# A change to a kernel

A Trainium2 kernel in raw Bass. Each change is traced through the code before it is run; then its result is given, and at the end why.

## The inputs

From the reference program:

~~~python
kernel_name = 'mk_early_fusion_d2_tok_img1024_r4_f9e221'
~~~

The reference program's inputs, by name, type and shape:

~~~text
x: float32 [64, 3, 96, 96]
txt: float32 [64, 32, 256]
L0_tok_W: float32 [256, 768]
L0_tok_b: float32 [256]
L0_tok_cls_token: float32 [1, 1, 256]
L0_tok_pos_embed: float32 [1, 37, 256]
L0_attn_Wk: float32 [256, 256]
L0_attn_bk: float32 [256]
L0_attn_Wq: float32 [256, 256]
L0_attn_bq: float32 [256]
L0_attn_Wv: float32 [256, 256]
L0_attn_bv: float32 [256]
L0_attn_Wp: float32 [256, 256]
L0_attn_bp: float32 [256]
L0_ffn_W1: float32 [1024, 256]
L0_ffn_b1: float32 [1024]
L0_ffn_W2: float32 [256, 1024]
L0_ffn_b2: float32 [256]
L1_attn_B_w: float32 [128, 256]
L1_attn_C_w: float32 [256, 128]
L1_attn_log_A: float32 [128]
L1_attn_D_param: float32 [256]
L1_ffn_router_w: float32 [256, 8]
L1_ffn_w0_kernel: float32 [8, 256, 1368]
L1_ffn_w1_kernel: float32 [8, 256, 1368]
L1_ffn_wo_kernel: float32 [8, 1368, 256]
~~~

## The kernel

This version passes the check below. Parts that the changes do not touch are left out, as marked.

~~~python
from contextlib import ExitStack
import concourse.bass as bass
from concourse import mybir
F32 = mybir.dt.float32
F32R = mybir.dt.float32r
BF16 = mybir.dt.bfloat16
U32 = mybir.dt.uint32
ALU = mybir.AluOpType
ACT = mybir.ActivationFunctionType
AX = mybir.AxisListType.X
P = 128
B = 64
NPATCH = 36
NTXT = 32
L = 1 + NPATCH + NTXT
D = 256
KD = D // P
NTOK = B * L
SEQ = 4
T = SEQ * L
NCH = B // SEQ
TT = 92
TPC = T // TT
NTILE = NTOK // TT
G = 8
TPG = NTILE // G
GSEQ = B // G
PD = 768
KP = PD // P
GP = GSEQ * NPATCH
F = 1024
KF = F // P
NS = 128
E = 8
# ... lines 35 to 37 left out
NH = len(HT)
# ... lines 39 to 47 left out
QEPS = 1e-5
SCALE = float(D) ** -0.5
MASKED = -1e30
ROUND = 12582912.0
# ... lines 52 to 55 left out
def fixed(c):
    return isinstance(c, int)
def fusion_kernel(nc, patches, txt, cls, pos0, pos, tok_b, w_patch, w_k, w_q, w_vT, w_p, b_k, b_q, b_v, b_p,
# ... lines 59 to 61 left out
    with ctx:
        def sem(name):
            return ctx.enter_context(nc.semaphore(name))
        def sbuf(stack, name, shape, dt=F32):
            return stack.enter_context(nc.sbuf_tensor(name, shape, dt))
        xrows = nc.dram_tensor("xrows", (NROW, ROW), F32).ap()
        idt = sbuf(ctx, "idt", [P, P])
        wst = sbuf(ctx, "wst", [P, 2 * KD, H])
        wost = sbuf(ctx, "wost", [P, NH, D])
        pre = ExitStack()
        h = sbuf(pre, "h", [TT, NTILE, D])
        xt = sbuf(pre, "xt", [TT, TPC, D])
        xhi = [sbuf(pre, f"xhi{u}", [P, KD, T], F32R) for u in range(2)]
        xlo = [sbuf(pre, f"xlo{u}", [P, KD, T], F32R) for u in range(2)]
        oT = sbuf(pre, "oT", [P, KD, T])
        st = sbuf(pre, "st", [TT, TPC, 6])
        mv = sbuf(pre, "mv", [TT, TPC, 2])
        ve = sbuf(pre, "ve", [TT, TPC])
        rstd = sbuf(pre, "rstd", [TT, TPC])
# ... lines 81 to 86 stand in the diff
        clo = sbuf(pre, "clo", [P, D], F32R)
        dmat = sbuf(pre, "dmat", [P, KD, P])
        dhi = sbuf(pre, "dhi", [P, KD, P], F32R)
        dlo = sbuf(pre, "dlo", [P, KD, P], F32R)
        at = sbuf(pre, "at", [P, L])
        lat = sbuf(pre, "lat", [P, 1])
        dpt = sbuf(pre, "dpt", [P, KD])
        bkt = sbuf(pre, "bkt", [P, KD])
        bqt = sbuf(pre, "bqt", [P, KD])
        bvt = sbuf(pre, "bvt", [P, KD])
# ... lines 97 to 100 left out
        gsum = sbuf(pre, "gsum", [P, 2])
        gam = sbuf(pre, "gam", [P, 2])
        ginv = sbuf(pre, "ginv", [P, 2])
# ... lines 104 to 106 left out
        upf = sbuf(pre, "upf", [TT, TT])
        up = sbuf(pre, "up", [TT, TT], BF16)
        ones = sbuf(pre, "ones", [TT, TT], BF16)
        tno = sbuf(pre, "tno", [TT, NTILE])
        layers = ExitStack()
        w1st = sbuf(layers, "w1st", [P, KD, F])
        w1q = sbuf(layers, "w1q", [P, KD, F], F32R)
        w2q = sbuf(layers, "w2q", [P, KF, D], F32R)
        khi = sbuf(layers, "khi", [P, KD, D], F32R)
        klo = sbuf(layers, "klo", [P, KD, D], F32R)
        qhi = sbuf(layers, "qhi", [P, KD, D], F32R)
        qlo = sbuf(layers, "qlo", [P, KD, D], F32R)
        vhi = sbuf(layers, "vhi", [P, KD, D], F32R)
        vlo = sbuf(layers, "vlo", [P, KD, D], F32R)
        bvx = sbuf(layers, "bvx", [P, KD, L])
        bvp = sbuf(layers, "bvp", [L, D])
        cosT = sbuf(layers, "cosT", [P, L])
        sinT = sbuf(layers, "sinT", [P, KD, L])
# ... lines 125 to 131 left out
        wplo = sbuf(embed_, "wplo", [P, KP, D], F32R)
        posb = sbuf(embed_, "posb", [P, KD, NPATCH])
        clst = sbuf(embed_, "clst", [P, KD])
        pos0t = sbuf(embed_, "pos0t", [P, KD])
        tokbt = sbuf(embed_, "tokbt", [P, KD])
# ... lines 137 to 143 stand in the diff
        vp = [sbuf(layers, f"vp{u}", [L, SEQ, D]) for u in range(2)]
        wm = sbuf(layers, "wm", [L, T])
        wa = sbuf(layers, "wa", [L, T])
        we = sbuf(layers, "we", [L, T])
        wl = sbuf(layers, "wl", [L, T])
# ... lines 149 to 154 left out
        shi = [sbuf(pre, f"shi{u}", [P, T], F32R) for u in range(2)]
        slo = [sbuf(pre, f"slo{u}", [P, T], F32R) for u in range(2)]
# ... lines 157 to 191 left out
        def psum(name):
            return ctx.enter_context(nc.psum_tensor(name, [P, 1024], F32))
        X, O, S, R = psum("X"), psum("O"), psum("S"), psum("R")
        def banks(t, n, m=P):
            return t[0:m, :].rearrange("p (k n) -> p k n", k=2)[:, :, 0:n]
# ... lines 197 to 206 stand in the diff
        lg_ps lg_taken tno_done rt rt_act rt_pe scattered xz_done
        w_load wo_load w_hi w_lo wo_hi wo_lo row0 row1 row2 gx_ps gx_hi gx_lo meta
        up_ps gl_done hm_done mhi_done mlo_done y_ps y_sb added settled""".split()
        s = {n: sem(n) for n in names}
        patch_loaded, txt_loaded, row_loaded = [s["patch0"], s["patch1"]], [s["txt0"], s["txt1"]], [s["row0"], s["row1"], s["row2"]]
# ... lines 212 to 223 stand in the diff
        def pipeline(e, body, first, end):
            for c in range(first):
                body(c, c % 2, c // 2)
            with e.Fori(first // 2, NCH // 2 - 1) as i:
                body(i * 2, 0, i)
# ... lines 229 to 231 left out
        def live(c, lag):
            return not fixed(c) or 0 <= c - lag < NCH
        def live_group(i, lag):
            return not fixed(i) or 0 <= i - lag < G
        def tiles(a, c, n=TPC):
            return a[:, c * n:(c + 1) * n, :] if fixed(c) else a[:, bass.ds(c * n, n), :]
        N_FIRST, N_LOADED = 6, 24
# ... lines 239 to 243 left out
        k_st, q_st, v_st, p_st = (wst_view(KD * D, KP * D + i * KD * D, KD) for i in range(4))
        c_st = wflat[:, 3584:3584 + D]
        b_st = wst_view(KD * NS, 3840, KD)
        w2_st = oflat[:, 0:KF * D].rearrange("p (k n) -> p k n", k=KF)
# ... lines 248 to 251 left out
        before = S[0:TT, 640:640 + TPG * 2 * E].rearrange("p (t e) -> p t e", e=2 * E)
# ... lines 253 to 256 left out
        def load_expert(sp, e):
# ... lines 258 to 261 left out
            full = NH - 1
# ... lines 263 to 275 left out
        def _(sp):
            for dst, src in ((idt[:], ident), (wst_view(1536, 0, KP), w_patch), (clst[:], cls), (pos0t[:], pos0),
                             (posb[:], pos), (tokbt[:], tok_b)):
                sp.dma_start(dst, src).then_inc(s["first_loaded"], 16)
            for g in range(2):
                sp.dma_start(pst[g][:], patches[g]).then_inc(patch_loaded[g], 16)
                sp.dma_start(tst[g], txt[g]).then_inc(txt_loaded[g], 16)
# ... lines 283 to 287 left out
            ):
                sp.dma_start(dst, src).then_inc(s["loaded"], 16)
            sp.dma_start(rev[:], revno).then_inc(s["loaded"], 16)
            sp.dma_start(upf[:], upper).then_inc(s["loaded"], 16)
            sp.dma_start(tno[:], tokno).then_inc(s["loaded"], 16)
            with sp.Fori(1, G // 2) as i:
                for u in range(2):
                    one = bass.ds(i * 2 + u, 1)
                    sp.wait_ge(s["elo_done"], i * 2 + (u - 1))
                    sp.dma_start(pst[u][:], patches[one].rearrange("a p b n -> (a p) b n")).then_inc(patch_loaded[u], 16)
                    sp.wait_ge(s["e_txt"], i * 2 + (u - 1))
                    sp.dma_start(tst[u], txt[one].rearrange("a p k b n -> (a p) k b n")).then_inc(txt_loaded[u], 16)
            sp.wait_ge(s["zero_ready"], 2)
            sp.dma_start(xrows.rearrange("(p a) n -> p a n", p=P),
# ... lines 302 to 307 stand in the diff
                sp.dma_start(out.rearrange("(t p) n -> p t n", p=TT)[:, bass.ds(c * TPC, TPC), :],
                             tiles(h, c)).then_inc(s["h_out"], 16)
            sp.wait_ge(s["scattered"], 16 * 2 * NTILE)
            sp.wait_ge(s["h_out"], 16 * NCH)
            for j in range(NJ):
                load_rows(sp, 0, j)
            with sp.Fori(0, E - 1) as e:
                sp.wait_ge(s["w_lo"], e * NH + NH)
                sp.wait_ge(s["wo_lo"], e * NH + NH)
                load_expert(sp, e + 1)
                for j in range(NJ):
                    sp.wait_ge(s["gx_ps"], e * NJ + j + 1)
                    sp.wait_ge(s["meta"], e * NJ + j + 1)
                    load_rows(sp, e + 1, j)
            sp.wait_ge(s["h_out"], 16 * NCH)
            sp.wait_ge(s["added"], 16 * ST * NJ * E)
        def ln_stats(dve, n, c):
# ... lines 325 to 330 stand in the diff
                i = nc.vector.bn_aggr(mv[:, t, :], st[:, t, :])
            i.then_inc(s["mv_done"], 1)
# ... lines 333 to 340 stand in the diff
                dve.wait_ge(s["xT_done"], n)
            for t in range(TPC):
                i = nc.vector.tensor_scalar(xt[:, t, :], tiles(h, c)[:, t, :], mv[:, t, 0:1], rstd[:, t:t + 1],
                                            ALU.subtract, ALU.mult)
            i.then_inc(s["xn_done"], 1)
        def ln_transpose(pe, n):
            pe.wait_ge(s["xn_done"], n + 1)
            for t in range(TPC):
                for k in range(KD):
                    i = nc.tensor.transpose(banks(X, T)[:, k, t * TT:(t + 1) * TT], xt[:, t, k * P:(k + 1) * P],
                                            idt[0:TT, 0:TT])
            i.then_inc(s["xT_done"], 1)
        def ln_hi(act, n, u):
            act.wait_ge(s["xT_done"], n + 1)
            nc.scalar.activation(xhi[u][:], banks(X, T), ACT.Copy).then_inc(s["hi_done"], 1)
        def ln_lo(dve, n, u):
            dve.wait_ge(s["hi_done"], n + 1)
            nc.vector.tensor_tensor(xlo[u][:], banks(X, T), xhi[u][:].bitcast(F32), ALU.subtract).then_inc(s["lo_done"], 1)
        def add_back(dve, r, c):
            dve.wait_ge(s["res_tr"], r + 1)
            nc.vector.tensor_tensor(tiles(h, c), tiles(h, c), tok3(X), ALU.add).then_inc(s["res_added"], 1)
        def back_transpose(pe, r, n):
            pe.wait_ge(s["res_sb"], r + 1)
            pe.wait_ge(s["lo_done"], n + 1)
# ... lines 365 to 368 left out
        def mm3(o, ahi, alo, xh, xl, start, stop):
            nc.tensor.matmul(o, ahi, xh, start=start, stop=False)
            nc.tensor.matmul(o, ahi, xl, start=False, stop=False)
            return nc.tensor.matmul(o, alo, xh, start=False, stop=stop)
        @block.tensor
        def _(pe):
# ... lines 375 to 388 left out
            def embed(g, u, first, last):
# ... lines 390 to 412 left out
            nc.tensor.matmul(R[:, 512:514], onesf[:], gsum[:], start=True, stop=True).then_inc(s["set_pe"], 1)
# ... lines 414 to 474 left out
            def ffn(c, u, first, last):
                n = c + NCH
                pe.wait_ge(s["lo_done"], n + 1)
                for f in range(KF):
                    if f >= 4 or not first:
                        pe.wait_ge(s["f_relu"], c * KF + f - 3)
# ... lines 481 to 486 left out
                    if f == 1:
                        pe.wait_ge(s["res_added"], NCH if fixed(c) and c < 2 else NCH + c - 2)
# ... lines 489 to 495 left out
                if last:
                    for f in range(KF):
                        down(c, f)
                        if f == 0:
                            pe.wait_ge(s["res_added"], NCH + c - 1)
# ... lines 501 to 506 stand in the diff
                pe.wait_ge(s["res_sb"], 2 * NCH + c)
                for m in range(KD):
                    ms = slice(m * P, (m + 1) * P)
                    o = banks(O, T)[:, m, :]
                    mm3(o, chi[:, ms], clo[:, ms], shi[u][:], slo[u][:], True, False)
                    i = mm3(o, dhi[:, m, :], dlo[:, m, :], xhi[u][:, m, :], xlo[u][:, m, :], False, True)
                i.then_inc(s["so_ps"], 1)
            def router_transpose(c):
                pe.wait_ge(s["rxn_done"], c + 1)
                if not (fixed(c) and c == 0):
                    pe.wait_ge(s["rx_done"], c)
                for t in range(TPC):
                    for k in range(KD):
                        i = nc.tensor.transpose(banks(R, T)[:, k, t * TT:(t + 1) * TT], rxt[:, t, k * P:(k + 1) * P],
# ... lines 521 to 531 left out
            def count_tokens(g):
                pe.wait_ge(s["rt"], g * RT_ALL + RT_CHOICES)
                nc.tensor.matmul(before, up[:], m16[:], start=True, stop=False)
                for t in range(TPG - 1):
                    n = TPG - 1 - t
                    nc.tensor.matmul(before[:, t + 1:, :], ones[:], m16[:, t:t + 1, :].to_broadcast([TT, n, 2 * E]),
                                     start=False, stop=t == TPG - 2)
                for t in range(TPG):
                    i = nc.tensor.matmul(counts, ones[:], m16[:, t, 0:E], start=t == 0, stop=t == TPG - 1)
# ... lines 541 to 546 stand in the diff
                        pe.wait_ge(s["s_scan"], c)
                    for k in range(KD):
                        i = mm3(state_ps, bhi[:, k, :], blo[:, k, :], xhi[u][:, k, :], xlo[u][:, k, :],
                                k == 0, k == KD - 1)
                    i.then_inc(s["s_ps"], 1)
                if live(c, 1):
                    ssm_out(c - 1, 1 - u)
                if u == 1 and live_group(half, ROUTE // 2):
# ... lines 555 to 563 stand in the diff
                    back_transpose(pe, 2 * NCH + c - 2, n + 1 if live(c, -1) else 3 * NCH - 1)
                if live(c, 3):
                    router_transpose(c - 3)
                if live(c, 4):
                    if u == 1 and live_group(half, ROUTE // 2):
                        pe.wait_ge(s["rt"], (half - ROUTE // 2) * RT_ALL + RT_TAKEN)
                    logits(c - 4, u)
            pipeline(pe, ssm, ROUTE, END)
            def gx_transpose(e, j, first):
                pe.wait_ge(row_loaded[j], e * 32 + 32)
                if not first:
                    pe.wait_ge(s["gx_lo"], e * NJ + j)
                n = CHUNKS[j][1]
                for t, (a0, a) in enumerate(slot_tiles(n)):
# ... lines 578 to 581 left out
            pe.wait_ge(s["rt"], G * RT_ALL)
            pe.sem_inc(s["y_ps"], 1)
            gx_transpose(0, 0, True)
            def expert(e, last):
                for j, (_, n) in enumerate(CHUNKS):
                    q = e * NJ + j
                    pe.wait_ge(s["gx_lo"], q + 1)
                    for i, (h0, hn) in enumerate(HT):
# ... lines 590 to 592 left out
                        for w in range(2):
                            for k in range(KD):
                                ins = mm3(banks((S, R)[i % 2], n, hn)[:, w, :], whi[:, w * KD + k, h0:h0 + hn],
                                          wlo[:, w * KD + k, h0:h0 + hn], gxhi[j][:, k, 0:n], gxlo[j][:, k, 0:n],
                                          k == 0, k == KD - 1)
                        ins.then_inc(s["up_ps"], 1)
# ... lines 599 to 602 left out
                    for t, (a0, a) in enumerate(slot_tiles(n)):
                        pe.wait_ge(s["y_sb"], q * ST + (ST, ST - 1, ST + 1)[t])
                        o = O[0:a, (t % 2) * 512:(t % 2) * 512 + D]
                        for i, (h0, hn) in enumerate(HT):
# ... lines 607 to 613 left out
                            ins = nc.tensor.matmul(o, ll, wohi[0:hn, i, :], start=False, stop=i == NH - 1)
                        ins.then_inc(s["y_ps"], 1)
# ... lines 616 to 619 left out
        def _(act):
            act.preload_act_table_set("natural_log_exp_and_others")
            act.wait_ge(s["first_loaded"], 16 * N_FIRST)
            nc.scalar.activation(wphi[:], wp_st, ACT.Copy).then_inc(s["wp_hi"], 1)
            def embed_out(g):
                for c, src in enumerate((X, O)):
                    act.wait_ge(s["e_tr"], g * 2 + c + 1)
                    nc.scalar.activation(tiles(h, g * 2 + c), tok3(src), ACT.Copy).then_inc(s["e_h"], 1)
            def embed(g, u, first, last):
                act.wait_ge(patch_loaded[u], (g - u) * 8 + 16 if not fixed(g) else 16 * (g // 2 + 1))
                if not (fixed(g) and g < 2):
                    act.wait_ge(s["e_ps"], g - 1)
                nc.scalar.activation(ehi[u][:], pst[u][:], ACT.Copy).then_inc(s["ehi_done"], 1)
                if not (fixed(g) and g < 2):
                    embed_out(g - 2)
# ... lines 635 to 652 stand in the diff
                if not (fixed(r) and r == 0):
                    act.wait_ge(s["res_tr"], r)
                if bias is None:
                    i = nc.scalar.activation(oT[:], banks(O, T), ACT.Copy)
# ... lines 657 to 660 left out
            def attention(c, u, first, last):
                for z, src, bias, ps_done, z_done, rot in (
                        (zk, S, bkt, s["k_ps"], s["zk_done"], s["kR_done"]), (zq, R, bqt, s["q_ps"], s["zq_done"], s["qR_done"])):
                    act.wait_ge(ps_done, c + 1)
                    if not first:
                        act.wait_ge(rot, c)
                    for m in range(KD):
                        i = nc.scalar.activation(z[:, m, :], banks(src, T)[:, m, :], ACT.Identity, bias=bias[:, m:m + 1])
                    i.then_inc(z_done, 1)
# ... lines 670 to 675 stand in the diff
                nc.scalar.activation(wa[:], wm[:], ACT.Abs).then_inc(s["wa_done"], 1)
                act.wait_ge(s["wa_done"], c + 1)
                nc.scalar.activation(we[:], wa[:], ACT.Exp, scale=-1.0).then_inc(s["we_done"], 1)
                act.wait_ge(s["we_done"], c + 1)
                nc.scalar.activation(wl[:], we[:], ACT.Ln, bias=1.0).then_inc(s["wl_done"], 1)
# ... lines 681 to 683 left out
            def ffn(c, u, first, last):
# ... lines 685 to 687 left out
                for f in range(KF):
                    act.wait_ge(s["f_ps"], c * KF + f + 1)
                    if f >= 4 or not first:
                        act.wait_ge(s["f_split"], c * KF + f - 3)
                    nc.scalar.activation(rf[f % 4][:], quarter[f % 4][:, 0:T], ACT.Relu, bias=b1t[:, f:f + 1])
                    if not first:
                        act.wait_ge(s["f_down"], (c - 1) * KF + f + 1)
                    nc.scalar.activation(hhi[:, f, :], quarter[f % 4][:, 0:T], ACT.Relu,
                                         bias=b1t[:, f:f + 1]).then_inc(s["f_relu"], 1)
                    if f == 1:
                        ln_hi(act, n + 1, 1 - u)
                if last:
                    result(NCH + c - 1, s["f_down"], c * KF, b2t)
                    result(NCH + c, s["f_down"], (c + 1) * KF, b2t)
# ... lines 702 to 714 stand in the diff
                        act.wait_ge(s["lg_ps"], c - 5)
                    nc.scalar.activation(xf[u][:], banks(R, T), ACT.Copy).then_inc(s["rx_done"], 1)
                if live(c, 1):
                    result(2 * NCH + c - 1, s["so_ps"], c, None)
                if u == 0 and live_group(half, ROUTE // 2):
                    g = half - ROUTE // 2
                    act.wait_ge(s["rt"], g * RT_ALL + 2)
                    nc.scalar.activation(r8[1][:], r8[0][:], ACT.Exp).then_inc(s["rt_act"], 1)
                if live(c, 3):
                    act.wait_ge(s["rnb_done"], c - 2)
                    if not (fixed(c) and c == 3):
                        act.wait_ge(s["rxT_done"], c - 3)
                    for dst, done in ((rxt[:], s["rxn_done"]), (tiles(rows, c - 3)[:, :, 0:D], s["rows_done"])):
                        for t in range(TPC):
# ... lines 729 to 734 stand in the diff
                nc.scalar.activation(whi[:, :, h0:h0 + hn], wst[:, :, h0:h0 + hn], ACT.Copy).then_inc(s["w_hi"], 1)
            act.wait_ge(s["scattered"], 16 * 2 * NTILE)
            act.wait_ge(s["h_out"], 16 * NCH)
            act.wait_ge(s["rt"], G * RT_ALL)
# ... lines 739 to 743 left out
            nc.scalar.activation(gxhi[0][:, :, 0:CHUNKS[0][1]], banks(X, CHUNKS[0][1]), ACT.Copy).then_inc(s["gx_hi"], 1)
            def expert(e, last):
                for j, (_, n) in enumerate(CHUNKS):
                    q = e * NJ + j
                    def hidden_hi(i):
                        hn = HT[i][1]
                        act.wait_ge(s["hm_done"], q * NH + i + 1 + NH)
                        nc.scalar.activation(mhi[0:hn, i, 0:n], hm[i % 2][0:hn, 0:n], ACT.Copy).then_inc(s["mhi_done"], 1)
# ... lines 752 to 773 left out
                    for t, (a0, a) in enumerate(slot_tiles(n)):
# ... lines 775 to 777 left out
                        nc.scalar.activation(ys[t][0:a, :], O[0:a, (t % 2) * 512:(t % 2) * 512 + D], ACT.Copy,
                                             scale=gate[j][0:a, t:t + 1]).then_inc(s["y_sb"], 1)
# ... lines 780 to 783 left out
        def _(dve):
            nc.vector.memset(mhalf[:], -0.5).then_inc(s["set_pool"], 1)
            nc.vector.memset(epst[:], EPS).then_inc(s["set_pool"], 1)
            nc.vector.memset(mone[:], -1.0).then_inc(s["set_pool"], 1)
            nc.vector.memset(onesf[:], 1.0).then_inc(s["set_pool"], 1)
            nc.vector.memset(ones[:], 1.0).then_inc(s["set_pool"], 1)
            dve.wait_ge(s["first_loaded"], 16 * N_FIRST)
            nc.vector.tensor_tensor(clst[:], clst[:], pos0t[:], ALU.add).then_inc(s["quant"], 1)
            nc.vector.tensor_tensor(posb[:], posb[:], tokbt[:].unsqueeze(2).to_broadcast([P, KD, NPATCH]),
                                    ALU.add).then_inc(s["quant"], 1)
            dve.wait_ge(s["quant"], 2)
# ... lines 795 to 798 left out
            nc.vector.tensor_tensor(wplo[:], wp_st, wphi[:].bitcast(F32), ALU.subtract).then_inc(s["wp_lo"], 1)
            def embed(g, u, first, last):
                def place_patches(g, u):
# ... lines 802 to 804 left out
                    for k in range(KD):
                        src = (S, R)[u][:, k * 512:k * 512 + GP].rearrange("p (b n) -> p b n", b=GSEQ)
                        i = nc.vector.tensor_tensor(emb[u][:, k, :, 1:1 + NPATCH], src,
                                                    posb[:, k:k + 1, :].to_broadcast([P, GSEQ, NPATCH]), ALU.add)
                    i.then_inc(s["e_emb"], 1)
                dve.wait_ge(s["ehi_done"], g + 1)
                nc.vector.tensor_tensor(elo[u][:], pst[u][:], ehi[u][:].bitcast(F32), ALU.subtract).then_inc(s["elo_done"], 1)
                if not first:
# ... lines 813 to 870 stand in the diff
                if not (fixed(c) and c < 2):
                    dve.wait_ge(s["ao_ps"], c - 1)
                nc.vector.tensor_tensor(vp[u][:], S[0:L, :].rearrange("p (b n) -> p b n", b=SEQ),
                                        bvp[:].unsqueeze(1).to_broadcast([L, SEQ, D]), ALU.add).then_inc(s["v_done"], 1)
                dve.wait_ge(s["w_ps"], c + 1)
                nc.vector.scalar_tensor_tensor(wm[:].rearrange("p (b l) -> p b l", b=SEQ),
                                               R[0:L, 0:T].rearrange("p (b l) -> p b l", b=SEQ), SCALE,
                                               msk[:].unsqueeze(1).to_broadcast([L, SEQ, L]),
                                               ALU.mult, ALU.add).then_inc(s["wm_done"], 1)
                if not first:
# ... lines 881 to 887 stand in the diff
            def ffn(c, u, first, last):
                n = c + NCH
                def split(f):
                    dve.wait_ge(s["f_relu"], c * KF + f + 1)
                    nc.vector.tensor_tensor(hlo[:, f, :], rf[f % 4][:], hhi[:, f, :].bitcast(F32),
                                            ALU.subtract).then_inc(s["f_split"], 1)
# ... lines 894 to 911 left out
            full = [TT, TPG, E]
# ... lines 913 to 916 left out
            def less_max(g):
                k = step(g, 1, V.tensor_reduce(r1[0][:], lg[:], AX, ALU.max))
                step(g, k, V.tensor_tensor(r8[0][:], lg[:], r1[0][:].unsqueeze(2).to_broadcast(full), ALU.subtract))
            def choose(g):
# ... lines 921 to 924 left out
                for choice in range(2):
                    src = r8[0] if choice == 0 else r8[2]
# ... lines 927 to 935 left out
            def take_counts(g):
                dve.wait_ge(s["rt_pe"], g + 1)
                k = step(g, RT_CHOICES + 1, V.tensor_scalar(cnt[:, 0, :], counts, float(CAP), None, ALU.min))
                step(g, k, V.tensor_copy(p16[:], before))
            def place(g):
# ... lines 941 to 953 left out
                k = step(g, k, V.scalar_tensor_tensor(t2[1][:], t2[1][:], BIG, t2[3][:], ALU.subtract, ALU.mult), k - 1)
                k = step(g, k, V.tensor_tensor(tiles(rows, g, TPG)[:, :, D + 1:], q16[:, :, 0:E], q16[:, :, E:], ALU.add), k - 1)
                k = step(g, k, V.tensor_scalar(tiles(slot, g, TPG), t2[1][:], BIG, None, ALU.add))
                assert k == RT_ALL + 1
# ... lines 958 to 963 stand in the diff
                        dve.wait_ge(s["s_lo"], c - 1)
                    for b in range(SEQ):
                        bs = slice(b * L, (b + 1) * L)
                        i = nc.vector.tensor_tensor_scan(hs[u][:, bs], at[:], state_ps[:, bs], 0.0, ALU.mult, ALU.add)
                    i.then_inc(s["s_scan"], 1)
# ... lines 969 to 1005 stand in the diff
            dve.wait_ge(s["scattered"], 16 * 2 * NTILE)
            dve.wait_ge(s["h_out"], 16 * NCH)
            def take_meta(e, j):
                dve.wait_ge(row_loaded[j], e * 32 + 32)
# ... lines 1010 to 1015 left out
            def gx_split(j, q):
                n = CHUNKS[j][1]
                dve.wait_ge(s["gx_hi"], q + 1)
                nc.vector.tensor_tensor(gxlo[j][:, :, 0:n], banks(X, n), gxhi[j][:, :, 0:n].bitcast(F32),
                                        ALU.subtract).then_inc(s["gx_lo"], 1)
            def split_w(e, i):
                h0, hn = HT[i]
                dve.wait_ge(s["w_hi"], e * NH + i + 1)
                nc.vector.tensor_tensor(wlo[:, :, h0:h0 + hn], wst[:, :, h0:h0 + hn],
                                        whi[:, :, h0:h0 + hn].bitcast(F32), ALU.subtract).then_inc(s["w_lo"], 1)
# ... lines 1026 to 1029 left out
            def expert(e, last):
                for j, (_, n) in enumerate(CHUNKS):
# ... lines 1032 to 1037 left out
                    for i, (h0, hn) in enumerate(HT):
# ... lines 1039 to 1044 left out
                        if j == 0:
                            dve.wait_ge(s["wo_hi"], e * NH + i + 1)
                            nc.vector.tensor_tensor(wolo[0:hn, i, :], wost[0:hn, i, :], wohi[0:hn, i, :].bitcast(F32),
                                                    ALU.subtract).then_inc(s["wo_lo"], 1)
# ... lines 1049 to 1061 left out
        def _(pool):
            nc.gpsimd.memset(zrow, 0.0).then_inc(s["zero_ready"], 1)
            pool.wait_ge(s["zero_ready"], 1)
            nc.gpsimd.memset(zrow[:, D:D + 1], BIG).then_inc(s["zero_ready"], 1)
            pool.wait_ge(s["set_pool"], 5)
            def embed(g, u, first, last):
                pool.wait_ge(txt_loaded[u], (g - u) * 8 + 16 if not fixed(g) else 16 * (g // 2 + 1))
                if not (fixed(g) and g < 2):
                    pool.wait_ge(s["e_tr"], g * 2 - 2)
                stand_alone(pool)
                for k in range(KD):
                    i = nc.gpsimd.tensor_copy(emb[u][:, k, :, 1 + NPATCH:], tst[u][:, k])
# ... lines 1074 to 1080 stand in the diff
            def ssm(c, u, half):
                if live_group(half, SCATTER // 2):
                    g = half - SCATTER // 2
                    pool.wait_ge(s["rt"], (g + 1) * RT_ALL)
                    pool.wait_ge(s["rows_done"], g * 2 + 2)
# ... lines 1086 to 1093 left out
                if live(c, 2):
# ... lines 1095 to 1098 left out
                    nc.gpsimd.tensor_tensor(rve[:], rmv[:, :, 1], epst[:], ALU.add).then_inc(s["rve_done"], 1)
                    nc.gpsimd.tensor_tensor(rmn[:], rmv[:, :, 0], mone[:], ALU.mult).then_inc(s["rmn_done"], 1)
# ... lines 1101 to 1104 left out
                    nc.gpsimd.tensor_tensor(rnb[:], rmn[:], rrstd[:], ALU.mult).then_inc(s["rnb_done"], 1)
# ... lines 1106 to 1169 left out
~~~

## The check

Each version is built for the chip and then run in the instruction-level simulator with its race detector on. The run must end, and the outputs must be finite and agree with the reference within bounds. A version can fail by a data race, a semaphore race, a deadlock, NaN or inf, wrong values, a read of memory that it has not written, or a refusal by the build. The simulator fills memory that was never written with NaN and refuses most reads of bytes that still belong to an earlier tile. The race detector takes semaphore waits and drains, with what follows from them, as order. Queue order serves between TensorE's matmuls and transposes, except in the row-tile case below; on another engine it does not order a compute instruction's write after an earlier compute instruction's read, whatever the distance. It also counts as data races, when nothing orders them, two engines on one PSUM bank and 32-partition quadrant, reads included; two matmuls from different row tiles of one tiling mode into one bank and quadrant; and two Pool instructions in which different Q7 cores both read or both write the same 16 partitions, the cores being counted from each operand's start partition. A wait on an engine's compute instruction covers its earlier compute instructions. Most reads of SBUF or PSUM bytes last written under another tensor's name are refused, padding included.

## Change 1, to the kernel above

~~~diff
--- before.py
+++ after.py
@@ -81,6 +81,8 @@
         mhalf = sbuf(pre, "mhalf", [TT, TPC])
         epst = sbuf(pre, "epst", [TT, TPC])
         mone = sbuf(pre, "mone", [TT, TPC])
+        mn = sbuf(pre, "mn", [TT, TPC])
+        nb = sbuf(pre, "nb", [TT, TPC])
         bhi = sbuf(pre, "bhi", [P, KD, NS], F32R)
         blo = sbuf(pre, "blo", [P, KD, NS], F32R)
         chi = sbuf(pre, "chi", [P, D], F32R)
@@ -137,7 +139,7 @@
         embed_.close()
         zk = sbuf(layers, "zk", [P, KD, T])
         zq = sbuf(layers, "zq", [P, KD, T])
-        ra = sbuf(layers, "ra", [P, KD, T])
+        ra = [sbuf(layers, f"ra{i}", [P, KD, T]) for i in range(2)]
         rb = sbuf(layers, "rb", [P, KD, T])
         kR = sbuf(layers, "kR", [P, KD, T])
         qR = sbuf(layers, "qR", [P, KD, T])
@@ -197,10 +199,10 @@
         def tok3(t):
             return t[0:TT, 0:TPC * D].rearrange("p (t n) -> p t n", t=TPC)
         quarter = [S[:, 0:512], S[:, 512:1024], R[:, 0:512], R[:, 512:1024]]
-        names = """first_loaded loaded patch0 patch1 txt0 txt1 set_hi set_gam set_dve set_act set_pe set_pool zero_ready quant passed
+        names = """first_loaded loaded gam_done ginv_done patch0 patch1 txt0 txt1 set_hi set_gam set_dve set_act set_pe set_pool zero_ready quant passed
         wp_hi wp_lo ehi_done elo_done e_ps e_emb e_txt e_tr e_h
-        bn_done mv_done ve_done rstd_done xn_done xT_done hi_done lo_done
-        k_ps q_ps v_ps zk_done zq_done rot_k rot_q kR_done qR_done v_done w_ps wm_done wa_done we_done wl_done
+        bn_done mv_done ve_done mn_done rstd_done nb_done xn_done xT_done hi_done lo_done
+        k_ps q_ps v_ps zk_done zq_done rk_cos rq_cos rot_k rot_q kR_done qR_done v_done w_ps wm_done wa_done we_done wl_done
         wp_done ao_ps f_ps f_relu f_split f_down s_ps s_scan s_hi s_lo so_ps
         res_sb res_tr res_added
         h_out rbn_done rmv_done rve_done rrs_done rmn_done rnb_done rxn_done rows_done rxT_done rx_done
@@ -212,12 +214,14 @@
         block = ctx.enter_context(nc.Block())
         def stand_alone(e):
             e.sem_inc(s["passed"], 1)
-        def chunks(e, body, n):
+        def chunks(e, body, n, before_last=None):
             body(0, 0, True, False)
             body(1, 1, False, False)
             with e.Fori(1, n // 2 - 1) as i:
                 body(i * 2, 0, False, False)
                 body(i * 2 + 1, 1, False, False)
+            if before_last:
+                before_last()
             body(n - 2, 0, False, False)
             body(n - 1, 1, False, True)
         ROUTE, SCATTER, END = 6, 8, NCH + 6
@@ -302,6 +306,8 @@
                          zrow.unsqueeze(1).to_broadcast([P, NROW // P, ROW])).then_inc(s["xz_done"], 16)
             sp.wait_ge(s["xz_done"], 16)
             sp.wait_ge(s["set_dve"], 3)
+            sp.wait_ge(s["set_pe"], 2)
+            sp.wait_ge(s["quant"], 2 + 6 * KF)
             load_expert(sp, 0)
             with sp.Fori(0, NCH) as c:
                 sp.wait_ge(s["res_added"], c + (2 * NCH + 1))
@@ -325,6 +331,8 @@
             for t in range(TPC):
                 i = nc.vector.bn_stats(st[:, t, :], tiles(h, c)[:, t, :])
             i.then_inc(s["bn_done"], 1)
+            if not (fixed(n) and n == 0):
+                dve.wait_ge(s["nb_done"], n)
             dve.wait_ge(s["bn_done"], n + 1)
             stand_alone(dve)
             for t in range(TPC):
@@ -333,8 +341,23 @@
         def ln_rstd(pool, n):
             pool.wait_ge(s["mv_done"], n + 1)
             nc.gpsimd.tensor_tensor(ve[:], mv[:, :, 1], epst[:], ALU.add).then_inc(s["ve_done"], 1)
+            nc.gpsimd.tensor_tensor(mn[:], mv[:, :, 0], mone[:], ALU.mult).then_inc(s["mn_done"], 1)
             pool.wait_ge(s["ve_done"], n + 1)
+            if not (fixed(n) and n == 0):
+                pool.wait_ge(s["xn_done"], n)
             nc.gpsimd.tensor_tensor(rstd[:], ve[:], mhalf[:], ALU.pow).then_inc(s["rstd_done"], 1)
+            pool.wait_ge(s["mn_done"], n + 1)
+            pool.wait_ge(s["rstd_done"], n + 1)
+            nc.gpsimd.tensor_tensor(nb[:], mn[:], rstd[:], ALU.mult).then_inc(s["nb_done"], 1)
+        def ln_norm_act(act, n, c):
+            act.wait_ge(s["nb_done"], n + 1)
+            act.wait_ge(s["xT_done"], n)
+            for t in range(TPC):
+                i = nc.scalar.activation(xt[:, t, :], tiles(h, c)[:, t, :], ACT.Identity,
+                                         scale=rstd[:, t:t + 1], bias=nb[:, t:t + 1])
+            i.then_inc(s["xn_done"], 1)
+        def ahead(c):
+            return c if not fixed(c) or c < NCH else c - NCH
         def ln_norm(dve, n, c):
             dve.wait_ge(s["rstd_done"], n + 1)
             if not (fixed(n) and n == 0):
@@ -501,6 +524,7 @@
                             back_transpose(pe, NCH + c - 1, n + 1)
                     pe.wait_ge(s["res_added"], NCH + c)
                     back_transpose(pe, NCH + c, n + 1)
+            pe.wait_ge(s["quant"], 2 + 6 * KF)
             chunks(pe, ffn, NCH)
             def ssm_out(c, u):
                 pe.wait_ge(s["s_lo"], c + 1)
@@ -541,6 +565,9 @@
                 i.then_inc(s["rt_pe"], 1)
             def ssm(c, u, half):
                 n = c + 2 * NCH
+                if live(c, -1):
+                    pe.wait_ge(s["res_added"], 2 * NCH if fixed(c) and c < 2 else 2 * NCH + c - 2)
+                    ln_transpose(pe, n + 1)
                 if live(c, 0):
                     pe.wait_ge(s["lo_done"], n + 1)
                     if not (fixed(c) and c == 0):
@@ -555,9 +582,6 @@
                     if live(c, 5):
                         pe.wait_ge(s["lg_taken"], c - 4)
                     count_tokens(half - ROUTE // 2)
-                if live(c, -1):
-                    pe.wait_ge(s["res_added"], 2 * NCH if fixed(c) and c < 2 else 2 * NCH + c - 2)
-                    ln_transpose(pe, n + 1)
                 if live(c, 2):
                     if not live(c, -1):
                         pe.wait_ge(s["res_added"], 2 * NCH + c - 2)
@@ -635,18 +659,19 @@
                 if last:
                     embed_out(g - 1)
                     embed_out(g)
-            chunks(act, embed, G)
-            act.wait_ge(s["loaded"], 16 * N_LOADED)
-            act.wait_ge(s["set_dve"], 1)
-            nc.scalar.activation(w1q[:], w1st[:], ACT.Abs, accum_out=gsum[:, 0:1]).then_inc(s["set_gam"], 1)
-            nc.scalar.activation(w2q[:], w2_st, ACT.Abs, accum_out=gsum[:, 1:2]).then_inc(s["set_gam"], 1)
-            for dst, src in ((khi, k_st), (qhi, q_st), (bhi, b_st), (dhi, dmat[:])):
-                nc.scalar.activation(dst[:], src, ACT.Copy)
-            nc.scalar.activation(chi[:], c_st, ACT.Copy)
+            def split_weights():
+                act.wait_ge(s["loaded"], 16 * N_LOADED)
+                act.wait_ge(s["set_dve"], 1)
+                for dst, src in ((khi, k_st), (qhi, q_st), (bhi, b_st), (dhi, dmat[:])):
+                    nc.scalar.activation(dst[:], src, ACT.Copy)
+                nc.scalar.activation(chi[:], c_st, ACT.Copy).then_inc(s["set_hi"], 1)
+                nc.scalar.activation(w1q[:], w1st[:], ACT.Abs, accum_out=gsum[:, 0:1]).then_inc(s["set_gam"], 1)
+                nc.scalar.activation(w2q[:], w2_st, ACT.Abs, accum_out=gsum[:, 1:2]).then_inc(s["set_gam"], 1)
+                nc.scalar.activation(at[:], lat[:].to_broadcast([P, L]), ACT.Exp).then_inc(s["set_act"], 1)
+            chunks(act, embed, G, split_weights)
             act.wait_ge(s["set_pe"], 1)
             nc.scalar.activation(vhi[:], banks(S, D), ACT.Copy)
             nc.scalar.activation(bvp[:], R[0:L, 0:D], ACT.Copy).then_inc(s["set_hi"], 1)
-            nc.scalar.activation(at[:], lat[:].to_broadcast([P, L]), ACT.Exp).then_inc(s["set_act"], 1)
             ln_hi(act, 0, 0)
             def result(r, src_done, count, bias):
                 act.wait_ge(src_done, count)
@@ -670,6 +695,7 @@
                 ln_hi(act, c + 1, 1 - u)
                 if not first:
                     result(c - 1, s["ao_ps"], c, bpt)
+                ln_norm_act(act, c + 2, ahead(c + 2))
                 act.wait_ge(s["wm_done"], c + 1)
                 if not first:
                     act.wait_ge(s["wp_done"], c)
@@ -702,13 +728,13 @@
             chunks(act, ffn, NCH)
             def ssm(c, u, half):
                 n = c + 2 * NCH
+                if live(c, -1):
+                    ln_hi(act, n + 1, 1 - u)
                 if live(c, 0):
                     act.wait_ge(s["s_scan"], c + 1)
                     if not (fixed(c) and c < 2):
                         act.wait_ge(s["so_ps"], c - 1)
                     nc.scalar.activation(shi[u][:], hs[u][:], ACT.Copy).then_inc(s["s_hi"], 1)
-                if live(c, -1):
-                    ln_hi(act, n + 1, 1 - u)
                 if live(c, 4):
                     act.wait_ge(s["rxT_done"], c - 3)
                     if not (fixed(c) and c < 6):
@@ -729,6 +755,8 @@
                             i = nc.scalar.activation(dst[:, t, :], tiles(h, c - 3)[:, t, :], ACT.Identity,
                                                      scale=rrstd[:, t:t + 1], bias=rnb[:, t:t + 1])
                         i.then_inc(done, 1)
+                if live(c, -2):
+                    ln_norm_act(act, n + 2, c + 2)
             pipeline(act, ssm, ROUTE, END)
             def split_w(e, i, a=0):
                 h0, hn = HT[i]
@@ -813,58 +841,46 @@
                     place_patches(g - 1, 1 - u)
                 if last:
                     place_patches(g, u)
-            chunks(dve, embed, G)
-            dve.wait_ge(s["loaded"], 16 * N_LOADED)
-            for m in range(KD):
-                nc.vector.tensor_scalar(dmat[:, m, :], idt[:], dpt[:, m:m + 1], None, ALU.mult)
-            nc.vector.tensor_copy(up[:], upf[:])
-            nc.vector.tensor_copy(bvx[:], bvt[:].unsqueeze(2).to_broadcast([P, KD, L])).then_inc(s["set_dve"], 1)
+            def split_weights():
+                dve.wait_ge(s["loaded"], 16 * N_LOADED)
+                for m in range(KD):
+                    nc.vector.tensor_scalar(dmat[:, m, :], idt[:], dpt[:, m:m + 1], None, ALU.mult)
+                nc.vector.tensor_copy(up[:], upf[:])
+                nc.vector.tensor_copy(bvx[:], bvt[:].unsqueeze(2).to_broadcast([P, KD, L])).then_inc(s["set_dve"], 1)
+                dve.wait_ge(s["set_hi"], 1)
+                for lo, src, hi in ((klo, k_st, khi), (qlo, q_st, qhi), (blo, b_st, bhi), (dlo, dmat[:], dhi), (clo, c_st, chi)):
+                    i = nc.vector.tensor_tensor(lo[:], src, hi[:].bitcast(F32), ALU.subtract)
+                i.then_inc(s["set_dve"], 1)
+            chunks(dve, embed, G, split_weights)
+            dve.wait_ge(s["e_h"], 1)
+            ln_stats(dve, 0, 0)
+            dve.wait_ge(s["set_hi"], 2)
+            nc.vector.tensor_tensor(vlo[:], banks(S, D), vhi[:].bitcast(F32), ALU.subtract).then_inc(s["set_dve"], 1)
             dve.wait_ge(s["set_pe"], 2)
-            nc.vector.tensor_scalar(gam[:], R[:, 512:514], 1.0 / (D * F), QEPS, ALU.mult, ALU.add).then_inc(s["quant"], 1)
-            dve.wait_ge(s["quant"], 3)
-            nc.vector.reciprocal(ginv[:], gam[:]).then_inc(s["quant"], 1)
-            dve.wait_ge(s["quant"], 4)
-            n = 4
-            for i, (w, wq) in enumerate(((w1st[:], w1q), (w2_st, w2q))):
-                nc.vector.tensor_scalar(w, w, ginv[:, i:i + 1], ROUND, ALU.mult, ALU.add).then_inc(s["quant"], 1)
-                dve.wait_ge(s["quant"], n + 1)
-                nc.vector.tensor_scalar(w, w, ROUND, 1.0, ALU.subtract, ALU.min).then_inc(s["quant"], 1)
-                dve.wait_ge(s["quant"], n + 2)
-                ins = nc.vector.tensor_scalar(wq[:], w, -1.0, None, ALU.max)
-                n += 2
-            ins.then_inc(s["set_dve"], 1)
-            dve.wait_ge(s["set_hi"], 1)
-            for lo, src, hi in ((klo, k_st, khi), (qlo, q_st, qhi), (blo, b_st, bhi), (dlo, dmat[:], dhi),
-                                (clo, c_st, chi), (vlo, banks(S, D), vhi)):
-                ins = nc.vector.tensor_tensor(lo[:], src, hi[:].bitcast(F32), ALU.subtract)
-            ins.then_inc(s["set_dve"], 1)
-            dve.wait_ge(s["e_h"], 2 * G)
-            ln_stats(dve, 0, 0)
+            nc.vector.tensor_scalar(gam[:], R[:, 512:514], 1.0 / (D * F), QEPS, ALU.mult, ALU.add).then_inc(s["gam_done"], 1)
+            dve.wait_ge(s["gam_done"], 1)
+            nc.vector.reciprocal(ginv[:], gam[:]).then_inc(s["ginv_done"], 1)
             ln_norm(dve, 0, 0)
             ln_lo(dve, 0, 0)
             ln_stats(dve, 1, 1)
             ln_norm(dve, 1, 1)
-            def ahead(c):
-                return c if not fixed(c) or c < NCH else c - NCH
-            def rotate(c, z, z_done, half_done, dst, dst_done, first):
+            def rotate(c, z, i, z_done, cos_done, half_done, dst, dst_done, first):
                 def seqs(a):
                     return a.rearrange("p k (b l) -> p k b l", b=SEQ)
                 dve.wait_ge(z_done, c + 1)
-                full = [P, KD, SEQ, L]
-                nc.vector.tensor_tensor(seqs(ra[:]), seqs(z[:]),
-                                        cosT[:].unsqueeze(1).unsqueeze(1).to_broadcast(full), ALU.mult)
                 for k in range(KD):
-                    i = nc.vector.tensor_tensor(seqs(rb[:])[:, k], seqs(z[:])[:, 1 - k],
-                                                sinT[:, k:k + 1, :].to_broadcast([P, SEQ, L]), ALU.mult)
-                i.then_inc(half_done, 1)
+                    ins = nc.vector.tensor_tensor(seqs(rb[:])[:, k], seqs(z[:])[:, 1 - k],
+                                                  sinT[:, k:k + 1, :].to_broadcast([P, SEQ, L]), ALU.mult)
+                ins.then_inc(half_done, 1)
                 dve.wait_ge(half_done, c + 1)
+                dve.wait_ge(cos_done, c + 1)
                 if not first:
                     dve.wait_ge(s["w_ps"], c)
-                nc.vector.tensor_tensor(dst[:], ra[:], rb[:], ALU.add).then_inc(dst_done, 1)
+                nc.vector.tensor_tensor(dst[:], ra[i][:], rb[:], ALU.add).then_inc(dst_done, 1)
             def attention(c, u, first, last):
-                rotate(c, zk, s["zk_done"], s["rot_k"], kR, s["kR_done"], first)
+                rotate(c, zk, 0, s["zk_done"], s["rk_cos"], s["rot_k"], kR, s["kR_done"], first)
                 dve.wait_ge(s["kR_done"], c + 1)
-                rotate(c, zq, s["zq_done"], s["rot_q"], qR, s["qR_done"], first)
+                rotate(c, zq, 1, s["zq_done"], s["rq_cos"], s["rot_q"], qR, s["qR_done"], first)
                 ln_lo(dve, c + 1, 1 - u)
                 ln_stats(dve, c + 2, ahead(c + 2))
                 dve.wait_ge(s["v_ps"], c + 1)
@@ -881,7 +897,6 @@
                     add_back(dve, c - 1, c - 1)
                 dve.wait_ge(s["wl_done"], c + 1)
                 nc.vector.scalar_tensor_tensor(wp[u][:], wm[:], 0.0, wl[:], ALU.max, ALU.add).then_inc(s["wp_done"], 1)
-                ln_norm(dve, c + 2, ahead(c + 2))
                 if last:
                     add_back(dve, c, c)
             chunks(dve, attention, NCH)
@@ -958,6 +973,9 @@
             nc.vector.tensor_copy(rows[:, :, D], tno[:]).then_inc(s["tno_done"], 1)
             def ssm(c, u, half):
                 n = c + 2 * NCH
+                g = half - ROUTE // 2
+                if live(c, -1):
+                    ln_lo(dve, n + 1, 1 - u)
                 if live(c, 0):
                     dve.wait_ge(s["s_ps"], c + 1)
                     if not (fixed(c) and c < 2):
@@ -969,37 +987,33 @@
                 if live(c, 5):
                     dve.wait_ge(s["lg_ps"], c - 4)
                     nc.vector.tensor_copy(lg[:, (1 - u) * TPC:(2 - u) * TPC, :], logit_ps).then_inc(s["lg_taken"], 1)
-                if live(c, -1):
-                    ln_lo(dve, n + 1, 1 - u)
-                if live(c, 2):
-                    add_back(dve, 2 * NCH + c - 2, c - 2)
                 if u == 0 and live_group(half, ROUTE // 2):
                     dve.wait_ge(s["lg_taken"], c - 4)
-                    less_max(half - ROUTE // 2)
+                    less_max(g)
+                if live(c, -2):
+                    ln_stats(dve, n + 2, c + 2)
                 if live(c, 0):
                     dve.wait_ge(s["s_hi"], c + 1)
                     nc.vector.tensor_tensor(slo[u][:], hs[u][:], shi[u][:].bitcast(F32), ALU.subtract).then_inc(s["s_lo"], 1)
+                if live(c, 2):
+                    add_back(dve, 2 * NCH + c - 2, c - 2)
                 if u == 1 and live_group(half, ROUTE // 2):
-                    take_counts(half - ROUTE // 2)
-                if live(c, -2):
-                    ln_stats(dve, n + 2, c + 2)
+                    take_counts(g)
                 if live(c, 2):
                     dve.wait_ge(s["res_added"], 2 * NCH + c - 1)
-                    if not (fixed(c) and c == 2):
-                        dve.wait_ge(s["rnb_done"], c - 2)
                     stand_alone(dve)
                     for t in range(TPC):
                         i = nc.vector.bn_stats(rst[:, t, :], tiles(h, c - 2)[:, t, :])
                     i.then_inc(s["rbn_done"], 1)
+                    if not (fixed(c) and c == 2):
+                        dve.wait_ge(s["rnb_done"], c - 2)
                     dve.wait_ge(s["rbn_done"], c - 1)
                     stand_alone(dve)
                     for t in range(TPC):
                         i = nc.vector.bn_aggr(rmv[:, t, :], rst[:, t, :])
                     i.then_inc(s["rmv_done"], 1)
                 if live_group(half, ROUTE // 2):
-                    (choose, place)[u](half - ROUTE // 2)
-                if live(c, -2):
-                    ln_norm(dve, n + 2, c + 2)
+                    (choose, place)[u](g)
             pipeline(dve, ssm, ROUTE + 2, END)
             dve.sem_inc(s["hm_done"], NH)
             dve.sem_inc(s["mlo_done"], 1)
@@ -1074,7 +1088,39 @@
                 i.then_inc(s["e_txt"], 1)
             chunks(pool, embed, G)
             ln_rstd(pool, 0)
-            with pool.Fori(1, 2 * NCH + 2) as n:
+            ln_rstd(pool, 1)
+            def ternary(f):
+                if f == 0:
+                    pool.wait_ge(s["ginv_done"], 1)
+                n = 6 * f
+                blocks = [(w1st[:, :, f * P:(f + 1) * P], w1q[:, :, f * P:(f + 1) * P]), (w2_st[:, f, :], w2q[:, f, :])]
+                for i, (w, _) in enumerate(blocks):
+                    nc.gpsimd.tensor_scalar(w, w, ginv[:, i:i + 1], ROUND, ALU.mult, ALU.add).then_inc(s["quant"], 1)
+                pool.wait_ge(s["quant"], n + 2 + 2)
+                for w, _ in blocks:
+                    nc.gpsimd.tensor_scalar(w, w, ROUND, 1.0, ALU.subtract, ALU.min).then_inc(s["quant"], 1)
+                pool.wait_ge(s["quant"], n + 4 + 2)
+                for w, wq in blocks:
+                    nc.gpsimd.tensor_scalar(wq, w, -1.0, None, ALU.max).then_inc(s["quant"], 1)
+            def cosines(c):
+                for z, i, z_done, dst_done, cos_done in ((zk, 0, s["zk_done"], s["kR_done"], s["rk_cos"]),
+                                                         (zq, 1, s["zq_done"], s["qR_done"], s["rq_cos"])):
+                    pool.wait_ge(z_done, c + 1)
+                    if not (fixed(c) and c == 0):
+                        pool.wait_ge(dst_done, c)
+                    stand_alone(pool)
+                    full = [P, KD, SEQ, L]
+                    nc.gpsimd.tensor_tensor(ra[i][:].rearrange("p k (b l) -> p k b l", b=SEQ),
+                                            z[:].rearrange("p k (b l) -> p k b l", b=SEQ),
+                                            cosT[:].unsqueeze(1).unsqueeze(1).to_broadcast(full), ALU.mult).then_inc(cos_done, 1)
+            for c in range(KF):
+                cosines(c)
+                ln_rstd(pool, c + 2)
+                ternary(c)
+            with pool.Fori(KF, NCH) as c:
+                cosines(c)
+                ln_rstd(pool, c + 2)
+            with pool.Fori(NCH + 2, 2 * NCH + 2) as n:
                 ln_rstd(pool, n)
             pool.wait_ge(s["xz_done"], 16)
             pool.wait_ge(s["tno_done"], 1)
~~~

### Trace

1. The hunks in order.
   - New `mn` and `nb`; `ra` becomes two buffers of KD*T*4 = 2208 bytes.
   - Semaphores `gam_done`, `ginv_done`, `mn_done`, `nb_done`, `rk_cos`, `rq_cos`; `chunks` gains `before_last`.
   - SP waits `set_pe` 2 and `quant` 2+6*KF = 50 before `load_expert(sp, 0)`.
   - `ln_stats` waits `nb_done`; `ln_rstd` also makes `mn` and `nb`; `ln_norm_act` normalizes on ScalarE.
   - PE waits `quant` 50 before ffn; in `ssm` its `ln_transpose(pe, n + 1)` moves to the front.
   - ACT and DVE weight splitting move into `before_last`.
   - ACT attention and ssm call `ln_norm_act`; ACT ssm puts `ln_hi` first.
   - DVE: earlier `ln_stats(0)`, no ternary work, cosine product moved out, ssm reordered with `ln_lo` first.
   - Pool: `ternary`, `cosines`, split rstd loops.

2. Do `mn`, `nb`, `rstd` and `mv` have ordered reuse? At call n Pool waits `mv_done` n+1. DVE raised that after `dve.wait_ge(s["nb_done"], n)`, so Pool's read of `mn` and `rstd` at n-1 is over before `mn` and `ve` are rewritten. `rstd` is rewritten only after `xn_done` n, so the normalization n-1 (DVE or ACT) has read it, and `nb` follows `rstd_done`. The new `mv` comes after `nb_done` n, which covers Pool's reads. For `st`, DVE passes `ln_lo` (n-1) first, and that wait leads back through `xn_done` to `mv_done`. These close.

3. `xn_done` is raised by two engines. n = 0, 1 come from DVE, 2 to 17 from ACT in attention, 18 to 33 from DVE in ffn, 34 on from ACT. Can increments swap? Increment 2 (ACT) comes after `act.wait_ge(s["xT_done"], 2)`, and PE's second transpose waited for `xn_done` 2. At n = 18 `ln_norm` waits `xT_done` 18. Each handover is ordered.

4. `quant`: DVE adds 2 early. Pool f = 0 adds 2 and waits 4, adds 2 and waits 6, adds 2 to reach 8; f = 1 waits 10 and 12; f = 7 ends at 50. Every threshold equals all increments issued so far, so none can be met by others. `ginv_done` follows the reading of the `gsum` matmul, so `w1st` is not rewritten before ACT's Abs, provided PE's unseen wait on `set_gam` stands before that matmul. `wq` has unit values, exact in F32R, and PE waits 50 before ffn.

5. `cosines`: at c = 0 Pool waits `zk_done` 1, writes `ra[0]`, raises `rk_cos`; DVE's add waits `rk_cos` 1 and raises `kR_done`. At c = 1 ACT rewrites `zk` only after `kR_done` 1, and Pool rewrites `ra[0]` after `kR_done` 1. At c = 15 the counts are 16 and 15. All operands are SBUF, so the Trainium skill's rule (PSUM page) that GpSimd cannot touch PSUM is not broken.

6. `split_weights` runs after embed(5). ACT waits `set_dve` 1 and DVE waits `set_hi` 1. DVE raises `set_dve` before it waits, and the `loaded` DMAs are issued by SP ahead of its loop, so there is no cycle. `ln_stats(0)` reads h chunk 0 after `e_h` 1; chunk 1 is read after `set_hi` 2, which covers every ACT `embed_out`.

7. DVE reads `R[:, 512:514]` for `gam` after `set_dve` 3 now. Could PE's first q matmuls hit that bank? `ln_lo(dve, 0, 0)` comes after `gam`, and the matmuls take `xlo[0]`, which exists only then. PE's exact waits in attention are left out; the data dependence points to `lo_done` 1.

8. The ssm reorder on PE and the X banks. `ln_transpose(n + 1)` waits `res_added` 2*NCH + c - 2, reached by `add_back` in ssm(c-1). `back_transpose` waits `lo_done` of n+1, and the next trip waits for its `add_back`. X is safe: at c = 3 it waits 33, the count raised by chunk 0's `add_back` in ssm(2).

9. The same move and the buffers `xhi`/`xlo`. There are two: `xhi = [... for u in range(2)]`. Chunk c uses `xhi[u]`, u = c % 2. PE's ssm(c) issues, in the new order, `ln_transpose(pe, n + 1)`, the state matmuls on `xhi[u]`, then `ssm_out(c - 1, 1 - u)`. That function reads its own buffer: `mm3(o, dhi[:, m, :], dlo[:, m, :], xhi[u][:, m, :], xlo[u][:, m, :], False, True)`, which with argument 1-u is `xhi[1 - u]` and `xlo[1 - u]`.
   ACT's ssm(c) issues first `ln_hi(act, n + 1, 1 - u)`, that is `act.wait_ge(s["xT_done"], n + 2)` and a write of `xhi[1 - u]`. Does anything make this write wait for `ssm_out(c - 1)`?

10. By hand at c = 1, u = 1, n = 33. PE: transposes for n+1 = 34, `xT_done` becomes 35. Then the state matmuls of chunk 1 from `xhi[1]`, needing `lo_done` 34. Then `ssm_out(0, 0)`, which waits `s_lo` 1 and `res_sb` 32 and reads `xhi[0]`, `xlo[0]`, holding chunk 0.
    ACT: `ln_hi(act, 34, 0)` waits only `xT_done` 35, then writes `xhi[0]` with chunk 2. DVE: `ln_lo(dve, 34, 0)` waits `hi_done` 35 and writes `xlo[0]`.
    `so_ps` 1, the signal that `ssm_out(0)` has read them, is waited by ACT only later in ssm(1), in `result`. No wait on it lies ahead of the writes.

11. Could an earlier wait order it? Before the change `ln_transpose` stood after `ssm_out` on PE, so `xT_done` 35 covered the reads: per the Trainium skill (TensorE page), matmuls start and complete in program order. The move takes away exactly that cover. `xT_done` 35 now covers only the state matmuls of ssm(0) and older work. `s_lo` and `res_sb` hold PE back and not ACT, and can only make its read later.

12. A middle trip, c = 8, u = 0, n = 40: ACT and DVE write `xhi[1]`, `xlo[1]` for chunk 9 after `xT_done` 42, while `ssm_out(7, 1)` still has to read chunk 7 there. The same holds for c = 1 to 14. At c = 0 there is no `ssm_out`; at c = 15 no `ln_hi`, as `live(15, -1)` is false; c = 16 is clean likewise.

13. Other ssm orders: DVE's `add_back` still precedes `take_counts`; PE issues `back_transpose` ahead of the `RT_TAKEN` wait, so no cycle forms. The rise in space is about 2.2 KiB in bytes freed by `embed_`; the total cannot be formed.

14. Weighing: the double-buffer overwrite holds on every schedule, since no wait exists between the PE reads and the ACT and DVE writes. Finite wrong values could follow, as chunk 2 may replace chunk 0 in the D term, but the detector would meet the unordered accesses first, in ssm(1). The forecast is a data race on `xhi[0]`, with `xlo[0]` beside it.

Verdict before the run: it fails with a data race (chance of passing: 4 in 100).

### Result

The version failed with a data race.

~~~text
RaceCondition: Single-core race (core 0)
WRITE(xhi0) without proper synchronization with prior op READ(xhi0) which is PE instruction #2859, but this WRITE is only synchronized with PE instructions through #2847.
Prior Instruction I-1847 :  PE Matmult out=[dt.float32@O_set:[[1024, 128], [1, 276]]] in=[dt.float32r@xhi0_set:[[552, 128], [1, 276]], dt.float32r@dlo_set:[[256, 128], [1, 128]]] start_tensor_calc=False stop_tensor_calc=True tile_size=(128, 128) tile_position=(0, 0) 
Current Instruction I-4976 : ACT Activation wait:S[xT_done]>=35 out=[dt.float32r@xhi0_set:[[552, 128], [1, 552]]] in=[dt.float32@X_set:[[1024, 128], [512, 2], [1, 276]], 0, 1, 0] func=ActivationFunctionType.Copy  update:S[hi_done]++1
~~~

## Trying a fix

Steps 9 to 12 found this: ACT I-4976, waiting `xT_done` 35, rewrites `xhi0`; `ssm_out(0)` reads it in PE #2859, while the wait covers only #2847. A `so_ps` wait before `ln_hi` supplies the order and keeps the transposes first; `hi_done` carries it to `xlo`.

~~~diff
--- before.py
+++ after.py
@@ -730,4 +730,6 @@
                 n = c + 2 * NCH
                 if live(c, -1):
+                    if live(c, 1):
+                        act.wait_ge(s["so_ps"], c)
                     ln_hi(act, n + 1, 1 - u)
                 if live(c, 0):
~~~

At c = 1 the count 1 comes from `ssm_out(0)`, whose `s_lo` 1 and `res_sb` 32 belong to earlier trips, so no cycle forms, and `lg_taken` is awaited only later on PE. The next increment of `so_ps` needs the next `lo_done`, after this wait. No space is added. Left over is a fault later in the reordered ssm, such as the left-out Pool lines or the router buffers; that risk is moderate. Chance of passing: 80 in 100.

The patched version passed the check.

The pass confirms that the added `so_ps` wait orders the `xhi` reads before ACT's write, and the `xlo` reads through `hi_done`. It was not run on a chip. This cures the fault: the count is raised by the last reading matmul, and the transposes stay first on PE. Given up is the overlap of `ln_hi` with the state matmuls and `ssm_out`. `ln_transpose` directly after `ssm_out`, before `count_tokens`, is another place to mend; that order was not run.

## Why change 1 failed

The rule: a buffer that one engine reads may be overwritten by another engine only when its last read is ordered before the write, by a wait or a drain or by what follows from them. It comes from the check and the code's semaphores. In the passing kernel the transposes stood after `ssm_out`, so `xT_done` was such a signal. A chip would be exposed too: the Trainium skill's architecture page calls unsynced concurrent access to the same memory a real hazard.

The trace in hindsight. The forecast was right. Step 9 posed the question, and steps 10 to 12 decided it; they hold. The message does not name `xlo[0]`, which step 10 puts beside it; the patched version orders it through `hi_done`.

False: step 8, "reached by `add_back` in ssm(c-1)". The awaited count is reached there only from c = 3. For c below 3 the wait is 32, reached in ffn.

Step 4's `set_gam` wait and step 7's `lo_done` wait in attention rest on left-out lines. The pass of the patched version shows no race there in the simulator.

To carry over. When a step that signals a semaphore is moved earlier on its engine, list the reads that its old place put before the signal, and check whether each overwrite that relied on the signal, directly or through a further one, still comes after them.
